# A change to a kernel

A Trainium2 kernel in raw Bass. Each change is traced through the code before it is run; then its result is given, and at the end why.

## The inputs

The reference program's inputs, by name, type and shape:

~~~text
x: float32 [32, 32, 128]
itok_B_0_63: int32 [32]
itok_B_0_2: int32 [32]
itok_B_0_7: int32 [32]
L0_cond_W: float32 [64, 128, 128]
L0_cond_b: float32 [64, 128]
L1_cond_W1: float32 [128, 32]
L1_cond_b1: float32 [32]
L1_cond_v: float32 [32]
L2_cond_weight: float32 [8, 128, 128]
L2_cond_bias: float32 [8, 128]
L3_cond_wi: float32 [512, 128]
L3_cond_wo: float32 [128, 512]
L3_cond_common_wi_a: float32 [16, 128]
L3_cond_common_wi_b: float32 [512, 16]
L3_cond_common_wo_a: float32 [16, 512]
L3_cond_common_wo_b: float32 [128, 16]
L3_cond_experts_wi_a: float32 [8, 16, 128]
L3_cond_experts_wi_b: float32 [8, 512, 16]
L3_cond_experts_wo_a: float32 [8, 16, 512]
L3_cond_experts_wo_b: float32 [8, 128, 16]
~~~

## The kernel

This version passes the check below. Parts that the changes do not touch are left out, as marked.

~~~python
from contextlib import ExitStack
import concourse.bass as bass
from concourse import mybir
F32 = mybir.dt.float32
F32R = mybir.dt.float32r
I32 = mybir.dt.int32
ALU = mybir.AluOpType
ACT = mybir.ActivationFunctionType
AX_X = mybir.AxisListType.X
P = 128
ALPHA = 2.0
NEG_INF = -1e30
def build_program(nc, x, cat_ids, type_ids, expert_ids, W0, b0, W1, b1, v, W2, b2, wi, wo,
                  cwi_a, cwi_b, cwo_a, cwo_b, ewi_a, ewi_b, ewo_a, ewo_b, out):
    B, S, D = x.shape
    NCAT = W0.shape[0]
    A = W1.shape[1]
    E = W2.shape[0]
    F = wi.shape[0]
    R = cwi_a.shape[0]
    Q = P // S
    NT = B // Q
    NG = NT // 2
    GB = 2 * Q
    HT = NT // 2
    HB = B // 2
    HN = HT * P
    NC = F // P
    assert D == P and S == 32 and A == 32 and E * R == P and HN == 512 and NT == 8 and NC == 4
    KB = NCAT + E
    DYN = 4
    PG = 2
    with ExitStack() as ctx:
        def sb(name, shape, dt=F32):
            return ctx.enter_context(nc.sbuf_tensor(name, shape, dt))
        def sem(name):
            return ctx.enter_context(nc.semaphore(name))
        bank = [ctx.enter_context(nc.psum_tensor(f"bank{i}", [P, 512], F32)) for i in range(8)]
        TURN = [bank[0], bank[1], bank[0], bank[1]]
        MIX = [bank[2], bank[3], bank[2], bank[2]]
        LOW2, OUT = bank[3], bank[4]
        RING = [bank[5], bank[6], bank[7]]
        ident = sb("ident", [P, P])
        quad = sb("quad", [P, Q, S])
# ... lines 45 to 48 left out
        krow = sb("krow", [KB, 1])
        oh_ids = sb("oh_ids", [KB, B], I32)
        oh_idf = sb("oh_idf", [KB, B])
        onehot = sb("onehot", [KB, NT, Q, S])
        ty_ids = sb("ty_ids", [P, B], I32)
# ... lines 54 to 67 left out
        ex_ids = sb("ex_ids", [P, B], I32)
        ex_f = sb("ex_f", [P, B])
        ex_off = sb("ex_off", [P, B])
        ex_le = sb("ex_le", [P, B])
        ex_mask = sb("ex_mask", [P, B])
        bias_rows = sb("bias_rows", [KB, 2 * D])
        w0_sb = sb("w0_sb", [P, B, D])
        w1_sb = sb("w1_sb", [P, A])
        b1_sb = sb("b1_sb", [P, 1])
        v_sb = sb("v_sb", [P, 1])
        v_blocks = sb("v_blocks", [P, Q, S])
        w2_nat = sb("w2_nat", [P, E, D])
        w2_t = sb("w2_t", [P, E, D])
        w2_sel = sb("w2_sel", [P, B, D])
        wi_nat = sb("wi_nat", [P, NC, D])
        wo_nat = sb("wo_nat", [P, P, NC])
        cwi_a_sb = sb("cwi_a_sb", [R, D])
        cwi_b_nat = sb("cwi_b_nat", [P, NC, R])
        cwo_a_sb = sb("cwo_a_sb", [R, P, NC])
        cwo_b_nat = sb("cwo_b_nat", [P, R])
        ewi_a_nat = sb("ewi_a_nat", [P, D])
# ... lines 89 to 91 left out
        ewo_b_nat = sb("ewo_b_nat", [P, E, R])
# ... lines 93 to 96 left out
        x0 = sb("x0", [P, NT, D])
        x0b = sb("x0b", [P, NT, D])
        b2tok = sb("b2tok", [P, NT, D])
        x0_t = sb("x0_t", [P, NT, P])
        x1 = sb("x1", [P, NT, D + 2])
        x1_t = sb("x1_t", [P, NT, P])
# ... lines 103 to 114 left out
        x3 = sb("x3", [P, NT, D])
# ... lines 116 to 122 left out
        mlp_t = [sb(f"mlp_t{h}", [P, HN]) for h in range(2)]
        out_sb = sb("out_sb", [P, NT, D])
        x_in = [sem(f"x_in{h}") for h in range(2)]
        w0_in = [sem(f"w0_in{g}") for g in range(NG)]
        w0_in_pool = [sem(f"w0_in_pool{g}") for g in range(NG)]
        oh_in, ty_in, ex_in, w1_in, b1_in, v_in, w2_in, bias_in = (sem(n) for n in (
            "oh_in", "ty_in", "ex_in", "w1_in", "b1_in", "v_in", "w2_in", "bias_in"))
        wi_in, wo_in, cwi_in, cwo_in, ewi_a_in, ewi_b_in, ewo_a_in, ewo_b_in = (sem(n) for n in (
            "wi_in", "wo_in", "cwi_in", "cwo_in", "ewi_a_in", "ewi_b_in", "ewo_a_in", "ewo_b_in"))
        out_done = sem("out_done")
        ident_zeroed, ident_ready, quad_step, quad_ready, rows_ready, bias_zeroed, ones_ready, x2b_ready = (
            sem(n) for n in ("ident_zeroed", "ident_ready", "quad_step", "quad_ready", "rows_ready",
                             "bias_zeroed", "ones_ready", "x2b_ready"))
        ewi_b_ready = sem("ewi_b_ready")
        x0_turned, x1_turned, x2_turned, x3_turned = (sem(f"x{k}_turned") for k in range(4))
        w2_turned, cb_turned, prep_turned, bias_spread = (sem(n) for n in (
# ... lines 139 to 141 left out
        low_done, hid_done, low2_done, mlp_done, mlp_turned = (sem(n) for n in (
            "low_done", "hid_done", "low2_done", "mlp_done", "mlp_turned"))
        x0_t_ready, x1_t_ready, x2_t_ready, x3_hi_ready = (sem(n) for n in (
            "x0_t_ready", "x1_t_ready", "x2_t_ready", "x3_hi_ready"))
        w2_t_act, w2_sel_act, prep_hi, b2tok_ready, attn_ready, exp_ready = (sem(n) for n in (
            "w2_t_act", "w2_sel_act", "prep_hi", "b2tok_ready", "attn_ready", "exp_ready"))
        low_hi_ready, hid_hi_ready, low2_hi_ready, mlp_copied = (sem(n) for n in (
            "low_hi_ready", "hid_hi_ready", "low2_hi_ready", "mlp_copied"))
        idf_ready, onehot_ready, ex_step, ex_ready, dist_step, dist_ready, ty_step, mask_step = (
            sem(n) for n in ("idf_ready", "onehot_ready", "ex_step", "ex_ready", "dist_step",
                             "dist_ready", "ty_step", "mask_step"))
        mask_ready, cnt_step, cnt_ready, v_ready, cb_ready, prep_lo, x0b_ready = (sem(n) for n in (
            "mask_ready", "cnt_step", "cnt_ready", "v_ready", "cb_ready", "prep_lo", "x0b_ready"))
        w2_t_dve, w2_sel_dve, x1_ready, masked, top_ready, below_ready, below_t_ready = (sem(n) for n in (
            "w2_t_dve", "w2_sel_dve", "x1_ready", "masked", "top_ready", "below_ready", "below_t_ready"))
        probs_ready, den_ready, rden_ready, x2_ready, x3_ready, x3_lo_ready = (sem(n) for n in (
            "probs_ready", "den_ready", "rden_ready", "x2_ready", "x3_ready", "x3_lo_ready"))
        hid_used = sem("hid_used")
        low_m, low_lo_ready, hid_lo_ready, low2_m, low2_lo_ready, out_ready = (sem(n) for n in (
            "low_m", "low_lo_ready", "hid_lo_ready", "low2_m", "low2_lo_ready", "out_ready"))
        def tiles(g):
            return slice(2 * g, 2 * g + 2)
        def group_bank(b, w=P):
            return b[:, 0:2 * w].rearrange("p (t n) -> p t n", t=2)
        x_tok = x.rearrange("b s d -> (b s) d").rearrange("(t p) d -> p t d", p=P)
        out_tok = out.rearrange("b s d -> (b s) d").rearrange("(t p) d -> p t d", p=P)
        cat_row = cat_ids.rearrange("(o b) -> o b", o=1)
        type_row = type_ids.rearrange("(o b) -> o b", o=1)
        expert_row = expert_ids.rearrange("(o b) -> o b", o=1)
        def gather_w0(eng, regs, b_first, n, landed):
            eng.load(regs[:n], cat_row[0:1, b_first:b_first + n])
            for k in range(n):
                cat = eng.snap(regs[k], min_val=0, max_val=NCAT - 1)
                b = b_first + k
                eng.dma_start(w0_sb[:, b, :], W0[bass.ds(cat, 1), :, :].rearrange("o d h -> (o d) h"))\
                   .then_inc(landed[b // GB], 16)
        block = ctx.enter_context(nc.Block())
        @block.sync
        def _(sp):
            regs = [sp.alloc_register(f"sp_cat{k}") for k in range(DYN)]
            sp.dma_start(x0[:, 0:HT, :], x_tok[:, 0:HT, :]).then_inc(x_in[0], 16)
            for g in range(NG):
                gather_w0(sp, regs, GB * g, 4, w0_in)
                gather_w0(sp, regs, GB * g + 4, GB - 4 - PG, w0_in)
                if g == 1:
                    sp.dma_start(x0[:, HT:NT, :], x_tok[:, HT:NT, :]).then_inc(x_in[1], 16)
                    sp.dma_start(wi_nat[:, :, :], wi.rearrange("(p c) d -> p c d", c=NC)).then_inc(wi_in, 16)
                    sp.dma_start(wo_nat[:, :, :], wo.rearrange("d (p c) -> d p c", c=NC)).then_inc(wo_in, 16)
            for h in range(2):
                sp.wait_ge(out_ready, h + 1)
                t = slice(HT * h, HT * h + HT)
                sp.dma_start(out_tok[:, t, :], out_sb[:, t, :]).then_inc(out_done, 16)
            sp.wait_ge(out_done, 32)
        @block.gpsimd
        def _(pool):
            regs = [pool.alloc_register(f"pool_cat{k}") for k in range(PG)]
            pool.memset(ident[:, :], 0.0).then_inc(ident_zeroed, 1)
            pool.wait_ge(ident_zeroed, 1)
            pool.affine_select(out=ident[:, :], in_=ident[:, :], compare_op=ALU.not_equal, fill=1.0, base=0,
                               pattern=[[-1, P]], channel_multiplier=1).then_inc(ident_ready, 1)
            gather_w0(pool, regs, GB - PG, PG, w0_in_pool)
            pool.memset(bias_rows[:, :], 0.0).then_inc(bias_zeroed, 1)
            pool.iota(prow[:, :], [[0, 1]], 0, channel_multiplier=1,
                      allow_small_or_imprecise_dtypes=True).then_inc(rows_ready, 1)
            pool.iota(krow[0:NCAT, :], [[0, 1]], 0, channel_multiplier=1,
                      allow_small_or_imprecise_dtypes=True).then_inc(rows_ready, 1)
            pool.wait_ge(rows_ready, 2)
            pool.iota(krow[NCAT:KB, :], [[0, 1]], 0, channel_multiplier=1,
                      allow_small_or_imprecise_dtypes=True).then_inc(rows_ready, 1)
            pool.wait_ge(rows_ready, 3)
            pool.iota(dist_all[:, :, :], [[S, Q], [1, S]], 0, channel_multiplier=-1,
                      allow_small_or_imprecise_dtypes=True).then_inc(rows_ready, 1)
            pool.memset(quad[:, :, :], 1.0).then_inc(quad_step, 1)
            pool.wait_ge(quad_step, 1)
            pool.affine_select(out=quad[:, :, :], in_=quad[:, :, :], compare_op=ALU.is_ge, fill=0.0, base=0,
                               pattern=[[-S, Q], [0, S]], channel_multiplier=1).then_inc(quad_step, 1)
            pool.wait_ge(quad_step, 2)
            pool.affine_select(out=quad[:, :, :], in_=quad[:, :, :], compare_op=ALU.is_ge, fill=0.0, base=S - 1,
                               pattern=[[S, Q], [0, S]], channel_multiplier=-1).then_inc(quad_ready, 1)
            pool.memset(x1[:, :, D:D + 2], 1.0).then_inc(ones_ready, 1)
            gather_w0(pool, regs, 2 * GB - PG, PG, w0_in_pool)
            pool.dma_start(ewi_b_nat[:, :, :, :], ewi_b.rearrange("e (p c) r -> p e c r", c=NC)).then_inc(ewi_b_in, 16)
            pool.dma_start(ewo_a_nat[:, :, :], ewo_a.rearrange("e r (p c) -> (e r) p c", c=NC)).then_inc(ewo_a_in, 16)
            pool.dma_start(ewo_b_nat[:, :, :], ewo_b.rearrange("e d r -> d e r")).then_inc(ewo_b_in, 16)
            pool.dma_start(cwo_a_sb[:, :, :], cwo_a.rearrange("r (p c) -> r p c", c=NC)).then_inc(cwo_in, 16)
            pool.dma_start(cwo_b_nat[:, :], cwo_b).then_inc(cwo_in, 16)
            for g in range(2, NG):
                gather_w0(pool, regs, GB * g + GB - PG, PG, w0_in_pool)
            pool.wait_ge(ewi_b_in, 16)
            pool.tensor_copy(ewi_b_sb[:, :, :, :].rearrange("p c e r -> p e c r"), ewi_b_nat[:, :, :, :])\
                .then_inc(ewi_b_ready, 1)
            for g in range(NG):
                pool.wait_ge(b2tok_ready, g + 1)
                pool.wait_ge(x2_ready, 2 * (g + 1))
                pool.tensor_tensor(x2b[:, tiles(g), :], x2[:, tiles(g), :], b2tok[:, tiles(g), :],
                                   ALU.add).then_inc(x2b_ready, 1)
        @block.tensor
        def _(pe):
# ... lines 240 to 255 left out
            def turn_w2(n, b):
                for k in range(4):
                    mm = pe.transpose(b[:, k * P:k * P + P], w2_nat[:, 4 * n + k, :], ident[:, :])
                mm.then_inc(w2_turned, 1)
# ... lines 260 to 264 left out
                                       w[:, Q * t + q, :], start=True, stop=True)
                mm.then_inc(done, 1)
            def layer0(g):
                pe.wait_ge(w0_in[g], 16 * (GB - PG))
                pe.wait_ge(w0_in_pool[g], 16 * PG)
                pe.wait_ge(x0_t_ready, g + 1)
                rows_times(x0_t, w0_sb, g, l0_done)
            def turn_x1(g):
                pe.wait_ge(x1_ready, g + 1)
                turn_x(x1, g, TURN[g], x1_turned)
# ... lines 275 to 294 left out
            def turn_x2(g):
                pe.wait_ge(x2_ready, 2 * (g + 1))
                turn_x(x2, g, TURN[g], x2_turned)
            def layer2(g):
                pe.wait_ge(x2_t_ready, g + 1)
                pe.wait_ge(w2_sel_act, (g + 1) * GB // 2)
                pe.wait_ge(w2_sel_dve, (g + 1) * GB // 2)
                rows_times(x2_t, w2_sel, g, l2_done)
            def turn_x3(g):
                pe.wait_ge(x3_ready, g + 1)
                turn_x(x3, g, TURN[g], x3_turned)
# ... lines 306 to 321 left out
            def low_rank(h):
                wait_ring(h, 0)
                pe.wait_ge(x3_hi_ready, 2 * (h + 1))
                pe.wait_ge(x3_lo_ready, 2 * (h + 1))
                three(ring(h, 0), "small", 0, half(x3_hi, h), half(x3_lo, h), True, True).then_inc(low_done, 1)
            def hidden_dense(h, c):
                wait_ring(h, c + 1)
                three(ring(h, c + 1), "wi", c, half(x3_hi, h), half(x3_lo, h), True, False)
# ... lines 330 to 342 left out
                    mm.then_inc(low2_done, 1)
            def out_dense(h, c):
                if c == 0 and h == 1:
                    pe.wait_ge(out_ready, 1)
                mm = three(OUT[:, :], "wo", c, hid_hi[c][:, :], hid_lo[c][:, :], c == 0, False)
                mm.then_inc(hid_used, 1)
            def out_expert(h):
                pe.wait_ge(low2_hi_ready, h + 1)
                pe.wait_ge(low2_lo_ready, h + 1)
                three(OUT[:, :], "small", 1, low_hi[1][h][:, :], low_lo[1][h][:, :], False, True)\
                    .then_inc(mlp_done, 1)
            def turn_mlp(h):
                pe.wait_ge(mlp_copied, h + 1)
                for k in range(HT):
                    mm = pe.transpose(OUT[:, k * P:k * P + P], mlp_t[h][:, k * P:k * P + P], ident[:, :])
                mm.then_inc(mlp_turned, 1)
            pe.wait_ge(ident_ready, 1)
            turn_x0(0, bank[5], 0)
            turn_x0(1, bank[4], 0)
            pe.wait_ge(w2_in, 16)
            turn_w2(0, bank[6])
            turn_w2(1, bank[7])
            pe.wait_ge(onehot_ready, 2)
            pe.wait_ge(bias_in, 32)
            spread_bias(0, bank[0])
            spread_bias(1, bank[1])
            layer0(0)
            pe.wait_ge(cwi_in, 32)
            pe.wait_ge(ewi_a_in, 16)
            pe.wait_ge(x0b_ready, 2)
            pe.wait_ge(b2tok_ready, 2)
            turn_x1(0)
            attn_product(0)
            layer0(1)
            pe.wait_ge(x0_t_ready, 2)
            for c in range(NC):
                mm = pe.transpose(bank[4][0:R, c * P:c * P + P], cwi_b_nat[:, c, :], ident[:, :])
            mm.then_inc(cb_turned, 1)
            score_product(0)
            turn_x1(1)
            attn_product(1)
            pe.wait_ge(x_in[1], 16)
            turn_x0(2, bank[5], 0)
            turn_x0(3, bank[5], 256)
            score_product(1)
            pe.wait_ge(wi_in, 16)
            pe.wait_ge(cb_ready, 1)
            pe.wait_ge(w2_t_act, 1)
            for c in range(NC):
                pe.matmul(bank[6][:, c * P:c * P + P], wi_nat[:, c, :], ident[:, :], start=True, stop=False)
                mm = pe.matmul(bank[6][:, c * P:c * P + P], cwi_a_sb[:, :], cb_t[:, c, :], start=False, stop=True)
            mm.then_inc(prep_turned, 1)
            pool_rows(0)
            pe.wait_ge(ewi_b_ready, 1)
            pe.wait_ge(w2_t_dve, 1)
            for c in range(NC):
                mm = pe.transpose(bank[7][:, c * P:c * P + P], ewi_b_sb[:, c, :, :].rearrange("p e r -> p (e r)"), ident[:, :])
            mm.then_inc(prep_turned, 1)
# ... lines 401 to 425 left out
            low_rank(0)
            hidden_dense(0, 0)
            hidden_dense(0, 1)
            pe.wait_ge(x3_lo_ready, 2)
            pe.wait_ge(onehot_ready, 2)
            spread_bias(2, bank[0])
            spread_bias(3, bank[1])
            layer0(2)
            hidden_low(0, 0)
            hidden_low(0, 1)
            pe.wait_ge(x1_ready, 3)
            layer0(3)
            hidden_dense(0, 2)
            hidden_low(0, 2)
            pe.wait_ge(x0b_ready, 4)
            pe.wait_ge(b2tok_ready, 4)
            turn_x1(2)
            out_low(0, 0)
            out_dense(0, 0)
            turn_x1(3)
            attn_product(2)
            hidden_dense(0, 3)
            hidden_low(0, 3)
            pe.wait_ge(attn_ready, 3)
            attn_product(3)
            out_low(0, 1)
            pe.wait_ge(attn_ready, 4)
            score_product(2)
            out_dense(0, 1)
            pe.wait_ge(masked, 3)
            score_product(3)
            out_low(0, 2)
            out_low(0, 3)
            pe.wait_ge(masked, 4)
            pool_rows(2)
            out_dense(0, 2)
            pe.wait_ge(x2_ready, 6)
            pool_rows(3)
            turn_x2(2)
            out_dense(0, 3)
            pe.wait_ge(x2_ready, 8)
            layer2(2)
            turn_x2(3)
            out_expert(0)
            pe.wait_ge(x3_ready, 3)
            layer2(3)
            turn_x3(2)
            turn_x3(3)
            turn_mlp(0)
            low_rank(1)
            for c in range(2):
                hidden_dense(1, c)
            for c in range(2):
                hidden_low(1, c)
            hidden_dense(1, 2)
            hidden_low(1, 2)
            out_low(1, 0)
            out_dense(1, 0)
            hidden_dense(1, 3)
            hidden_low(1, 3)
            out_low(1, 1)
            out_low(1, 2)
            out_dense(1, 1)
            out_low(1, 3)
            out_dense(1, 2)
            out_dense(1, 3)
            out_expert(1)
            turn_mlp(1)
        @block.scalar
        def _(act):
            regs = [act.alloc_register(f"act_ex{k}") for k in range(DYN)]
            def copy_turned(dst, b, g, col, turned, ready):
                act.wait_ge(turned, g + 1)
                act.copy(dst[:, tiles(g), :].rearrange("p t n -> p (t n)"), b[:, col:col + 2 * P]).then_inc(ready, 1)
# ... lines 500 to 505 left out
            def keep_b2(g, b):
                act.wait_ge(x0b_ready, g + 1)
                act.copy(b2tok[:, tiles(g), :], b[:, :].rearrange("p (t n) -> p t n", t=2)[:, :, D:2 * D])\
                   .then_inc(b2tok_ready, 1)
            def attn_tanh(g):
                act.wait_ge(attn_in, g + 1)
                act.activation(attn[:, tiles(g), :].rearrange("p t l -> p (t l)"), MIX[g][:, 0:2 * S], ACT.Tanh,
                               bias=b1_sb[:, :]).then_inc(attn_ready, 1)
            def exp_scores(g):
                act.wait_ge(below_t_ready, g + 1)
                act.activation(probs_t[:, tiles(g), :].rearrange("p t l -> p (t l)"),
                               below_t[:, tiles(g), :].rearrange("p t l -> p (t l)"), ACT.Exp).then_inc(exp_ready, 1)
# ... lines 518 to 526 left out
            def hidden_high(h, c):
                act.wait_ge(hid_done, 4 * h + c + 1)
                if h == 1:
                    act.wait_ge(hid_used, c + 1)
                act.activation(hid_hi[c][:, :], RING[(5 * h + c + 1) % 3][:, :], ACT.Relu).then_inc(hid_hi_ready, 1)
            def copy_mlp(h):
                act.wait_ge(mlp_done, h + 1)
                act.copy(mlp_t[h][:, :], OUT[:, :]).then_inc(mlp_copied, 1)
            act.dma_start(oh_ids[0:NCAT, :], cat_row.partition_broadcast(NCAT)).then_inc(oh_in, 16)
            act.dma_start(oh_ids[NCAT:KB, :], expert_row.partition_broadcast(E)).then_inc(oh_in, 16)
            act.dma_start(w2_nat[:, :, :], W2.rearrange("e o h -> o e h")).then_inc(w2_in, 16)
            act.wait_ge(bias_zeroed, 1)
            act.dma_start(bias_rows[0:NCAT, 0:D], b0).then_inc(bias_in, 16)
            act.dma_start(bias_rows[NCAT:KB, D:2 * D], b2).then_inc(bias_in, 16)
            act.dma_start(w1_sb[:, :], W1).then_inc(w1_in, 16)
            for q in range(Q):
                act.dma_start(b1_sb[q * S:q * S + S, :], b1.rearrange("(a o) -> a o", o=1)).then_inc(b1_in, 16)
                act.dma_start(v_sb[q * S:q * S + S, :], v.rearrange("(a o) -> a o", o=1)).then_inc(v_in, 16)
            act.dma_start(ty_ids[:, :], type_row.partition_broadcast(P)).then_inc(ty_in, 16)
            act.dma_start(ex_ids[:, :], expert_row.partition_broadcast(P)).then_inc(ex_in, 16)
            act.dma_start(cwi_a_sb[:, :], cwi_a).then_inc(cwi_in, 16)
            act.dma_start(cwi_b_nat[:, :, :], cwi_b.rearrange("(p c) r -> p c r", c=NC)).then_inc(cwi_in, 16)
            act.dma_start(ewi_a_nat[:, :], ewi_a.rearrange("e r d -> (e r) d")).then_inc(ewi_a_in, 16)
            copy_turned(x0_t, bank[5], 0, 0, x0_turned, x0_t_ready)
            copy_turned(x0_t, bank[4], 1, 0, x0_turned, x0_t_ready)
            act.wait_ge(w2_turned, 1)
            act.copy(w2_t[:, 0:4, :].rearrange("p e n -> p (e n)"), bank[6][:, :]).then_inc(w2_t_act, 1)
            keep_b2(0, bank[0])
            keep_b2(1, bank[1])
            act.wait_ge(w2_t_act, 1)
            act.wait_ge(w2_t_dve, 1)
            select_w2(0)
            copy_turned(x1_t, TURN[0], 0, 0, x1_turned, x1_t_ready)
            act.wait_ge(b1_in, 64)
            attn_tanh(0)
            select_w2(1)
            copy_turned(x1_t, TURN[1], 1, 0, x1_turned, x1_t_ready)
            attn_tanh(1)
            act.wait_ge(x0_turned, 4)
            copy_turned(x0_t, bank[5], 2, 0, x0_turned, x0_t_ready)
            copy_turned(x0_t, bank[5], 3, 256, x0_turned, x0_t_ready)
            exp_scores(0)
            prep_high(0, "wi", bank[6], NC * P)
            exp_scores(1)
# ... lines 571 to 578 left out
            select_w2(2)
            select_w2(3)
            low_high(0, 0, low_m, low_hi_ready)
            keep_b2(2, bank[0])
            keep_b2(3, bank[1])
            hidden_high(0, 0)
            hidden_high(0, 1)
            copy_turned(x1_t, TURN[2], 2, 0, x1_turned, x1_t_ready)
            hidden_high(0, 2)
            copy_turned(x1_t, TURN[3], 3, 0, x1_turned, x1_t_ready)
            attn_tanh(2)
            hidden_high(0, 3)
            attn_tanh(3)
            exp_scores(2)
            exp_scores(3)
            copy_turned(x2_t, TURN[2], 2, 0, x2_turned, x2_t_ready)
# ... lines 595 to 605 left out
        def _(dve):
# ... lines 607 to 675 left out
            def low_low(k, h, hi_ready, ready):
                dve.wait_ge(hi_ready, h + 1)
                dve.tensor_tensor(low_lo[k][h][:, :], low[k][h][:, :], low_hi[k][h][:, :].bitcast(F32), ALU.subtract)\
                   .then_inc(ready, 1)
# ... lines 680 to 682 left out
                                         in1=hid_hi[c][:, :].bitcast(F32), op0=ALU.max, op1=ALU.subtract)\
                   .then_inc(hid_lo_ready, 1)
            def finish(h):
                t = slice(HT * h, HT * h + HT)
                dve.wait_ge(mlp_turned, h + 1)
                dve.tensor_tensor(out_sb[:, t, :], OUT[:, :].rearrange("p (t n) -> p t n", t=HT), x3[:, t, :],
                                  ALU.add).then_inc(out_ready, 1)
            dve.wait_ge(oh_in, 32)
            dve.tensor_copy(oh_idf[:, :], oh_ids[:, :]).then_inc(idf_ready, 1)
            dve.wait_ge(idf_ready, 1)
            dve.wait_ge(rows_ready, 4)
            for h in range(2):
                dve.tensor_scalar(onehot[:, HT * h:HT * h + HT, :, :].rearrange("p t q s -> p (t q) s"),
                                  oh_idf[:, HB * h:HB * h + HB].unsqueeze(2).to_broadcast([KB, HB, S]),
                                  krow[:, :], None, ALU.is_equal).then_inc(onehot_ready, 1)
            add_b0(0, bank[0])
            add_b0(1, bank[1])
            dve.wait_ge(w2_turned, 2)
            dve.tensor_copy(w2_t[:, 4:8, :].rearrange("p e n -> p (e n)"), bank[7][:, :]).then_inc(w2_t_dve, 1)
            dve.wait_ge(quad_ready, 1)
            dve.wait_ge(v_in, 64)
            dve.tensor_scalar(v_blocks[:, :, :], quad[:, :, :], v_sb[:, :], None, ALU.mult).then_inc(v_ready, 1)
            dve.tensor_tensor(dist_own[:, :, :], dist_all[:, :, :], quad[:, :, :], ALU.mult).then_inc(dist_step, 1)
            dve.wait_ge(dist_step, 1)
            dve.tensor_reduce(dist[:, :], dist_own[:, :, :].rearrange("p q l -> p l q"), AX_X, ALU.add)\
               .then_inc(dist_ready, 1)
            dve.wait_ge(ty_in, 16)
            dve.tensor_copy(ty_f[:, :, :].rearrange("p t q -> p (t q)"), ty_ids[:, :]).then_inc(ty_step, 1)
            dve.wait_ge(ty_step, 1)
# ... lines 712 to 730 left out
            for n, part in enumerate((hide_a, hide_b, hide_c)):
                dve.tensor_tensor(part[:, :, :], is_ty[:, n, :].unsqueeze(2).to_broadcast([P, NT, S]),
                                  hide[:, n, :].unsqueeze(1).to_broadcast([P, NT, S]), ALU.mult).then_inc(mask_step, 1)
            dve.wait_ge(mask_step, 5)
            dve.tensor_tensor(hide_ab[:, :, :], hide_a[:, :, :], hide_b[:, :, :], ALU.add).then_inc(mask_step, 1)
            dve.wait_ge(mask_step, 7)
            dve.tensor_tensor(mask[:, :, :], hide_ab[:, :, :], hide_c[:, :, :], ALU.add).then_inc(mask_ready, 1)
            make_x1(0)
            dve.wait_ge(cnt_step, 2)
            dve.tensor_scalar(cnt_b[:, :], is_ty[:, 0, :], seen[:, 0:1], None, ALU.mult).then_inc(cnt_step, 1)
            dve.wait_ge(cnt_step, 3)
            dve.scalar_tensor_tensor(out=cnt_a[:, :], in0=is_ty[:, 1, :], scalar=seen[:, 1:2], in1=cnt_b[:, :],
# ... lines 743 to 750 left out
            dve.wait_ge(ex_step, 2)
            dve.tensor_scalar(ex_le[:, :], ex_off[:, :], 0.0, ALPHA, ALU.is_le, ALU.mult).then_inc(ex_step, 1)
            dve.wait_ge(ex_step, 3)
            dve.scalar_tensor_tensor(out=ex_mask[:, :], in0=ex_off[:, :], scalar=float(1 - R), in1=ex_le[:, :],
                                     op0=ALU.is_ge, op1=ALU.mult).then_inc(ex_ready, 1)
            dve.wait_ge(w2_t_act, 1)
            dve.wait_ge(w2_t_dve, 1)
            select_w2(0)
            make_x1(1)
            dve.wait_ge(cb_turned, 1)
            dve.tensor_scalar(cb_t[:, 0:NC, :].rearrange("r c n -> r (c n)"), bank[4][0:R, :], ALPHA, None, ALU.mult)\
               .then_inc(cb_ready, 1)
# ... lines 763 to 784 left out
            mask_low(0, 0, RING[0], low_done, low_m)
            select_w2(2)
            low_low(0, 0, low_hi_ready, low_lo_ready)
            add_b0(2, bank[0])
            add_b0(3, bank[1])
            make_x1(2)
            hidden_lo(0, 0)
            make_x1(3)
            hidden_lo(0, 1)
            select_w2(3)
            hidden_lo(0, 2)
            hidden_lo(0, 3)
            below_top(2)
            below_top(3)
            block_probs(2)
            block_probs(3)
# ... lines 801 to 805 left out
            make_x3(3)
            x3_low(2)
            x3_low(3)
            finish(0)
            mask_low(0, 1, RING[2], low_done, low_m)
            low_low(0, 1, low_hi_ready, low_lo_ready)
            for c in range(NC):
                hidden_lo(1, c)
            mask_low(1, 1, LOW2, low2_done, low2_m)
            low_low(1, 1, low2_hi_ready, low2_lo_ready)
            finish(1)
_INS = ["x", "itok_B_0_63", "itok_B_0_2", "itok_B_0_7", "L0_cond_W", "L0_cond_b", "L1_cond_W1", "L1_cond_b1",
# ... lines 818 to 820 left out
def kernel(**inputs):
# ... lines 822 to 827 left out
    for name in _INS:
        a = _np.ascontiguousarray(inputs[name])
        arrays[f"in_{name}_dram"] = a
        args.append(nc.dram_tensor(f"in_{name}_dram", a.shape, _mybir.dt.from_np(a.dtype), kind="ExternalInput").ap())
    shape = tuple(_np.shape(inputs["x"]))
    args.append(nc.dram_tensor("out_0_dram", shape, _mybir.dt.from_np(_np.dtype("float32")), kind="ExternalOutput").ap())
# ... lines 834 to 837 left out
~~~

## The check

Each version is built for the chip and then run in the instruction-level simulator with its race detector on. The run must end, and the outputs must be finite and agree with the reference within bounds. A version can fail by a data race, a semaphore race, a deadlock, NaN or inf, wrong values, a read of memory that it has not written, or a refusal by the build. The simulator fills memory that was never written with NaN and refuses most reads of bytes that still belong to an earlier tile. The race detector takes semaphore waits and drains, with what follows from them, as order. Queue order serves between TensorE's matmuls and transposes, except in the row-tile case below; on another engine it does not order a compute instruction's write after an earlier compute instruction's read, whatever the distance. It also counts as data races, when nothing orders them, two engines on one PSUM bank and 32-partition quadrant, reads included; two matmuls from different row tiles of one tiling mode into one bank and quadrant; and two Pool instructions in which different Q7 cores both read or both write the same 16 partitions, the cores being counted from each operand's start partition. A wait on an engine's compute instruction covers its earlier compute instructions. Most reads of SBUF or PSUM bytes last written under another tensor's name are refused, padding included.

## Change 1, to the kernel above

~~~diff
--- before.py
+++ after.py
@@ -36,6 +36,7 @@
         def sem(name):
             return ctx.enter_context(nc.semaphore(name))
         bank = [ctx.enter_context(nc.psum_tensor(f"bank{i}", [P, 512], F32)) for i in range(8)]
+        BIAS = [bank[0], bank[1], bank[3], bank[4]]
         TURN = [bank[0], bank[1], bank[0], bank[1]]
         MIX = [bank[2], bank[3], bank[2], bank[2]]
         LOW2, OUT = bank[3], bank[4]
@@ -70,6 +71,7 @@
         ex_off = sb("ex_off", [P, B])
         ex_le = sb("ex_le", [P, B])
         ex_mask = sb("ex_mask", [P, B])
+        warm = sb("warm", [1, 1])
         bias_rows = sb("bias_rows", [KB, 2 * D])
         w0_sb = sb("w0_sb", [P, B, D])
         w1_sb = sb("w1_sb", [P, A])
@@ -130,9 +132,10 @@
         wi_in, wo_in, cwi_in, cwo_in, ewi_a_in, ewi_b_in, ewo_a_in, ewo_b_in = (sem(n) for n in (
             "wi_in", "wo_in", "cwi_in", "cwo_in", "ewi_a_in", "ewi_b_in", "ewo_a_in", "ewo_b_in"))
         out_done = sem("out_done")
-        ident_zeroed, ident_ready, quad_step, quad_ready, rows_ready, bias_zeroed, ones_ready, x2b_ready = (
+        ident_zeroed, ident_ready, quad_step, quad_ready, rows_ready, ones_ready, x2b_ready = (
             sem(n) for n in ("ident_zeroed", "ident_ready", "quad_step", "quad_ready", "rows_ready",
-                             "bias_zeroed", "ones_ready", "x2b_ready"))
+                             "ones_ready", "x2b_ready"))
+        bias_zeroed, warm_done = sem("bias_zeroed"), sem("warm_done")
         ewi_b_ready = sem("ewi_b_ready")
         x0_turned, x1_turned, x2_turned, x3_turned = (sem(f"x{k}_turned") for k in range(4))
         w2_turned, cb_turned, prep_turned, bias_spread = (sem(n) for n in (
@@ -168,8 +171,8 @@
         cat_row = cat_ids.rearrange("(o b) -> o b", o=1)
         type_row = type_ids.rearrange("(o b) -> o b", o=1)
         expert_row = expert_ids.rearrange("(o b) -> o b", o=1)
-        def gather_w0(eng, regs, b_first, n, landed):
-            eng.load(regs[:n], cat_row[0:1, b_first:b_first + n])
+        def gather_w0(eng, regs, ids, b_first, n, landed):
+            eng.load(regs[:n], ids[0:1, b_first:b_first + n])
             for k in range(n):
                 cat = eng.snap(regs[k], min_val=0, max_val=NCAT - 1)
                 b = b_first + k
@@ -178,20 +181,22 @@
         block = ctx.enter_context(nc.Block())
         @block.sync
         def _(sp):
-            regs = [sp.alloc_register(f"sp_cat{k}") for k in range(DYN)]
+            regs = [sp.alloc_register(f"sp_cat{k}") for k in range(GB)]
+            sp.dma_start(oh_ids[0:NCAT, :], cat_row.partition_broadcast(NCAT)).then_inc(oh_in, 16)
             sp.dma_start(x0[:, 0:HT, :], x_tok[:, 0:HT, :]).then_inc(x_in[0], 16)
-            for g in range(NG):
-                gather_w0(sp, regs, GB * g, 4, w0_in)
-                gather_w0(sp, regs, GB * g + 4, GB - 4 - PG, w0_in)
-                if g == 1:
-                    sp.dma_start(x0[:, HT:NT, :], x_tok[:, HT:NT, :]).then_inc(x_in[1], 16)
-                    sp.dma_start(wi_nat[:, :, :], wi.rearrange("(p c) d -> p c d", c=NC)).then_inc(wi_in, 16)
-                    sp.dma_start(wo_nat[:, :, :], wo.rearrange("d (p c) -> d p c", c=NC)).then_inc(wo_in, 16)
+            gather_w0(sp, regs, cat_row, 0, GB - PG, w0_in)
+            sp.wait_ge(oh_in, 32)
+            gather_w0(sp, regs, oh_ids, GB, GB - PG, w0_in)
+            sp.dma_start(wi_nat[:, :, :], wi.rearrange("(p c) d -> p c d", c=NC)).then_inc(wi_in, 16)
+            sp.dma_start(wo_nat[:, :, :], wo.rearrange("d (p c) -> d p c", c=NC)).then_inc(wo_in, 16)
+            for g in range(2, NG):
+                gather_w0(sp, regs, oh_ids, GB * g, GB, w0_in)
             for h in range(2):
-                sp.wait_ge(out_ready, h + 1)
-                t = slice(HT * h, HT * h + HT)
-                sp.dma_start(out_tok[:, t, :], out_sb[:, t, :]).then_inc(out_done, 16)
-            sp.wait_ge(out_done, 32)
+                for k in range(2):
+                    g = 2 * h + k
+                    sp.wait_ge(out_ready, g + 1)
+                    sp.dma_start(out_tok[:, tiles(g), :], out_sb[:, tiles(g), :]).then_inc(out_done, 16)
+            sp.wait_ge(out_done, 16 * NG)
         @block.gpsimd
         def _(pool):
             regs = [pool.alloc_register(f"pool_cat{k}") for k in range(PG)]
@@ -199,16 +204,16 @@
             pool.wait_ge(ident_zeroed, 1)
             pool.affine_select(out=ident[:, :], in_=ident[:, :], compare_op=ALU.not_equal, fill=1.0, base=0,
                                pattern=[[-1, P]], channel_multiplier=1).then_inc(ident_ready, 1)
-            gather_w0(pool, regs, GB - PG, PG, w0_in_pool)
-            pool.memset(bias_rows[:, :], 0.0).then_inc(bias_zeroed, 1)
+            pool.iota(krow[0:NCAT, :], [[0, 1]], 0, channel_multiplier=1,
+                      allow_small_or_imprecise_dtypes=True).then_inc(rows_ready, 1)
+            pool.wait_ge(rows_ready, 1)
+            pool.iota(krow[NCAT:KB, :], [[0, 1]], 0, channel_multiplier=1,
+                      allow_small_or_imprecise_dtypes=True).then_inc(rows_ready, 1)
+            gather_w0(pool, regs, cat_row, GB - PG, PG, w0_in_pool)
+            pool.dma_start(x0[:, HT:NT, :], x_tok[:, HT:NT, :]).then_inc(x_in[1], 16)
+            pool.wait_ge(rows_ready, 2)
             pool.iota(prow[:, :], [[0, 1]], 0, channel_multiplier=1,
                       allow_small_or_imprecise_dtypes=True).then_inc(rows_ready, 1)
-            pool.iota(krow[0:NCAT, :], [[0, 1]], 0, channel_multiplier=1,
-                      allow_small_or_imprecise_dtypes=True).then_inc(rows_ready, 1)
-            pool.wait_ge(rows_ready, 2)
-            pool.iota(krow[NCAT:KB, :], [[0, 1]], 0, channel_multiplier=1,
-                      allow_small_or_imprecise_dtypes=True).then_inc(rows_ready, 1)
-            pool.wait_ge(rows_ready, 3)
             pool.iota(dist_all[:, :, :], [[S, Q], [1, S]], 0, channel_multiplier=-1,
                       allow_small_or_imprecise_dtypes=True).then_inc(rows_ready, 1)
             pool.memset(quad[:, :, :], 1.0).then_inc(quad_step, 1)
@@ -218,15 +223,17 @@
             pool.wait_ge(quad_step, 2)
             pool.affine_select(out=quad[:, :, :], in_=quad[:, :, :], compare_op=ALU.is_ge, fill=0.0, base=S - 1,
                                pattern=[[S, Q], [0, S]], channel_multiplier=-1).then_inc(quad_ready, 1)
-            pool.memset(x1[:, :, D:D + 2], 1.0).then_inc(ones_ready, 1)
-            gather_w0(pool, regs, 2 * GB - PG, PG, w0_in_pool)
+            gather_w0(pool, regs, cat_row, 2 * GB - PG, PG, w0_in_pool)
+            pool.dma_start(w2_nat[:, :, :], W2.rearrange("e o h -> o e h")).then_inc(w2_in, 16)
             pool.dma_start(ewi_b_nat[:, :, :, :], ewi_b.rearrange("e (p c) r -> p e c r", c=NC)).then_inc(ewi_b_in, 16)
+            pool.dma_start(cwi_b_nat[:, :, :], cwi_b.rearrange("(p c) r -> p c r", c=NC)).then_inc(cwi_in, 16)
+            pool.dma_start(cwi_a_sb[:, :], cwi_a).then_inc(cwi_in, 16)
+            pool.dma_start(ewo_b_nat[:, :, :], ewo_b.rearrange("e d r -> d e r")).then_inc(ewo_b_in, 16)
+            pool.dma_start(ewi_a_nat[:, :], ewi_a.rearrange("e r d -> (e r) d")).then_inc(ewi_a_in, 16)
+            pool.dma_start(cwo_b_nat[:, :], cwo_b).then_inc(cwo_in, 16)
             pool.dma_start(ewo_a_nat[:, :, :], ewo_a.rearrange("e r (p c) -> (e r) p c", c=NC)).then_inc(ewo_a_in, 16)
-            pool.dma_start(ewo_b_nat[:, :, :], ewo_b.rearrange("e d r -> d e r")).then_inc(ewo_b_in, 16)
             pool.dma_start(cwo_a_sb[:, :, :], cwo_a.rearrange("r (p c) -> r p c", c=NC)).then_inc(cwo_in, 16)
-            pool.dma_start(cwo_b_nat[:, :], cwo_b).then_inc(cwo_in, 16)
-            for g in range(2, NG):
-                gather_w0(pool, regs, GB * g + GB - PG, PG, w0_in_pool)
+            pool.dma_start(ex_ids[:, :], expert_row.partition_broadcast(P)).then_inc(ex_in, 16)
             pool.wait_ge(ewi_b_in, 16)
             pool.tensor_copy(ewi_b_sb[:, :, :, :].rearrange("p c e r -> p e c r"), ewi_b_nat[:, :, :, :])\
                 .then_inc(ewi_b_ready, 1)
@@ -265,8 +272,11 @@
                                        w[:, Q * t + q, :], start=True, stop=True)
                 mm.then_inc(done, 1)
             def layer0(g):
-                pe.wait_ge(w0_in[g], 16 * (GB - PG))
-                pe.wait_ge(w0_in_pool[g], 16 * PG)
+                if g < 2:
+                    pe.wait_ge(w0_in[g], 16 * (GB - PG))
+                    pe.wait_ge(w0_in_pool[g], 16 * PG)
+                else:
+                    pe.wait_ge(w0_in[g], 16 * GB)
                 pe.wait_ge(x0_t_ready, g + 1)
                 rows_times(x0_t, w0_sb, g, l0_done)
             def turn_x1(g):
@@ -343,7 +353,7 @@
                     mm.then_inc(low2_done, 1)
             def out_dense(h, c):
                 if c == 0 and h == 1:
-                    pe.wait_ge(out_ready, 1)
+                    pe.wait_ge(mlp_copied, 2)
                 mm = three(OUT[:, :], "wo", c, hid_hi[c][:, :], hid_lo[c][:, :], c == 0, False)
                 mm.then_inc(hid_used, 1)
             def out_expert(h):
@@ -352,49 +362,55 @@
                 three(OUT[:, :], "small", 1, low_hi[1][h][:, :], low_lo[1][h][:, :], False, True)\
                     .then_inc(mlp_done, 1)
             def turn_mlp(h):
-                pe.wait_ge(mlp_copied, h + 1)
-                for k in range(HT):
-                    mm = pe.transpose(OUT[:, k * P:k * P + P], mlp_t[h][:, k * P:k * P + P], ident[:, :])
-                mm.then_inc(mlp_turned, 1)
+                pe.wait_ge(x3_lo_ready, NG)
+                for g in (2 * h, 2 * h + 1):
+                    pe.wait_ge(mlp_copied, g + 1)
+                    if h == 1:
+                        pe.wait_ge(out_ready, g - 1)
+                    for k in range(2):
+                        t = 2 * (g % 2) + k
+                        mm = pe.transpose(TURN[g][:, k * P:k * P + P], mlp_t[h][:, t * P:t * P + P], ident[:, :])
+                    mm.then_inc(mlp_turned, 1)
             pe.wait_ge(ident_ready, 1)
             turn_x0(0, bank[5], 0)
-            turn_x0(1, bank[4], 0)
-            pe.wait_ge(w2_in, 16)
-            turn_w2(0, bank[6])
-            turn_w2(1, bank[7])
+            turn_x0(1, bank[6], 0)
             pe.wait_ge(onehot_ready, 2)
             pe.wait_ge(bias_in, 32)
-            spread_bias(0, bank[0])
-            spread_bias(1, bank[1])
+            for g, b in enumerate(BIAS):
+                spread_bias(g, b)
+            pe.wait_ge(x0_t_ready, 1)
+            turn_x0(2, bank[5], 0)
+            turn_x0(3, bank[5], 256)
             layer0(0)
+            pe.wait_ge(w2_in, 16)
+            pe.wait_ge(x0_t_ready, 2)
+            turn_w2(0, bank[7])
+            turn_w2(1, bank[6])
+            pe.wait_ge(x0b_ready, 4)
+            pe.wait_ge(b2tok_ready, 4)
+            turn_x1(0)
+            pe.wait_ge(w1_in, 16)
+            attn_product(0)
+            layer0(1)
             pe.wait_ge(cwi_in, 32)
             pe.wait_ge(ewi_a_in, 16)
-            pe.wait_ge(x0b_ready, 2)
-            pe.wait_ge(b2tok_ready, 2)
-            turn_x1(0)
-            attn_product(0)
-            layer0(1)
-            pe.wait_ge(x0_t_ready, 2)
             for c in range(NC):
                 mm = pe.transpose(bank[4][0:R, c * P:c * P + P], cwi_b_nat[:, c, :], ident[:, :])
             mm.then_inc(cb_turned, 1)
             score_product(0)
             turn_x1(1)
             attn_product(1)
-            pe.wait_ge(x_in[1], 16)
-            turn_x0(2, bank[5], 0)
-            turn_x0(3, bank[5], 256)
             score_product(1)
             pe.wait_ge(wi_in, 16)
             pe.wait_ge(cb_ready, 1)
-            pe.wait_ge(w2_t_act, 1)
+            pe.wait_ge(w2_t_dve, 1)
             for c in range(NC):
                 pe.matmul(bank[6][:, c * P:c * P + P], wi_nat[:, c, :], ident[:, :], start=True, stop=False)
                 mm = pe.matmul(bank[6][:, c * P:c * P + P], cwi_a_sb[:, :], cb_t[:, c, :], start=False, stop=True)
             mm.then_inc(prep_turned, 1)
             pool_rows(0)
             pe.wait_ge(ewi_b_ready, 1)
-            pe.wait_ge(w2_t_dve, 1)
+            pe.wait_ge(w2_t_act, 1)
             for c in range(NC):
                 mm = pe.transpose(bank[7][:, c * P:c * P + P], ewi_b_sb[:, c, :, :].rearrange("p e r -> p (e r)"), ident[:, :])
             mm.then_inc(prep_turned, 1)
@@ -426,69 +442,60 @@
             low_rank(0)
             hidden_dense(0, 0)
             hidden_dense(0, 1)
-            pe.wait_ge(x3_lo_ready, 2)
-            pe.wait_ge(onehot_ready, 2)
-            spread_bias(2, bank[0])
-            spread_bias(3, bank[1])
+            hidden_dense(0, 2)
             layer0(2)
             hidden_low(0, 0)
-            hidden_low(0, 1)
             pe.wait_ge(x1_ready, 3)
             layer0(3)
-            hidden_dense(0, 2)
+            hidden_low(0, 1)
+            pe.wait_ge(x3_lo_ready, 2)
+            turn_x1(2)
             hidden_low(0, 2)
-            pe.wait_ge(x0b_ready, 4)
-            pe.wait_ge(b2tok_ready, 4)
-            turn_x1(2)
-            out_low(0, 0)
-            out_dense(0, 0)
             turn_x1(3)
             attn_product(2)
-            hidden_dense(0, 3)
-            hidden_low(0, 3)
+            out_low(0, 0)
             pe.wait_ge(attn_ready, 3)
             attn_product(3)
-            out_low(0, 1)
+            out_dense(0, 0)
             pe.wait_ge(attn_ready, 4)
             score_product(2)
-            out_dense(0, 1)
+            hidden_dense(0, 3)
             pe.wait_ge(masked, 3)
             score_product(3)
+            hidden_low(0, 3)
+            out_low(0, 1)
             out_low(0, 2)
-            out_low(0, 3)
             pe.wait_ge(masked, 4)
             pool_rows(2)
-            out_dense(0, 2)
+            out_low(0, 3)
+            out_dense(0, 1)
             pe.wait_ge(x2_ready, 6)
             pool_rows(3)
             turn_x2(2)
-            out_dense(0, 3)
+            out_dense(0, 2)
             pe.wait_ge(x2_ready, 8)
             layer2(2)
             turn_x2(3)
-            out_expert(0)
+            out_dense(0, 3)
             pe.wait_ge(x3_ready, 3)
             layer2(3)
             turn_x3(2)
+            out_expert(0)
             turn_x3(3)
+            low_rank(1)
+            for c in range(3):
+                hidden_dense(1, c)
             turn_mlp(0)
-            low_rank(1)
-            for c in range(2):
-                hidden_dense(1, c)
-            for c in range(2):
+            for c in range(3):
                 hidden_low(1, c)
-            hidden_dense(1, 2)
-            hidden_low(1, 2)
             out_low(1, 0)
             out_dense(1, 0)
             hidden_dense(1, 3)
             hidden_low(1, 3)
-            out_low(1, 1)
-            out_low(1, 2)
-            out_dense(1, 1)
-            out_low(1, 3)
-            out_dense(1, 2)
-            out_dense(1, 3)
+            for c in range(1, NC):
+                out_low(1, c)
+            for c in range(1, NC):
+                out_dense(1, c)
             out_expert(1)
             turn_mlp(1)
         @block.scalar
@@ -531,40 +538,37 @@
                 act.activation(hid_hi[c][:, :], RING[(5 * h + c + 1) % 3][:, :], ACT.Relu).then_inc(hid_hi_ready, 1)
             def copy_mlp(h):
                 act.wait_ge(mlp_done, h + 1)
-                act.copy(mlp_t[h][:, :], OUT[:, :]).then_inc(mlp_copied, 1)
-            act.dma_start(oh_ids[0:NCAT, :], cat_row.partition_broadcast(NCAT)).then_inc(oh_in, 16)
+                for k in range(2):
+                    c = slice(2 * P * k, 2 * P * (k + 1))
+                    act.copy(mlp_t[h][:, c], OUT[:, c]).then_inc(mlp_copied, 1)
+            act.wait_ge(bias_zeroed, 1)
+            act.activation(warm[:, :], bias_rows[0:1, 0:1], ACT.Exp).then_inc(warm_done, 1)
+            act.dma_start(bias_rows[0:NCAT, 0:D], b0).then_inc(bias_in, 16)
             act.dma_start(oh_ids[NCAT:KB, :], expert_row.partition_broadcast(E)).then_inc(oh_in, 16)
-            act.dma_start(w2_nat[:, :, :], W2.rearrange("e o h -> o e h")).then_inc(w2_in, 16)
-            act.wait_ge(bias_zeroed, 1)
-            act.dma_start(bias_rows[0:NCAT, 0:D], b0).then_inc(bias_in, 16)
             act.dma_start(bias_rows[NCAT:KB, D:2 * D], b2).then_inc(bias_in, 16)
+            act.dma_start(ty_ids[:, :], type_row.partition_broadcast(P)).then_inc(ty_in, 16)
             act.dma_start(w1_sb[:, :], W1).then_inc(w1_in, 16)
             for q in range(Q):
                 act.dma_start(b1_sb[q * S:q * S + S, :], b1.rearrange("(a o) -> a o", o=1)).then_inc(b1_in, 16)
                 act.dma_start(v_sb[q * S:q * S + S, :], v.rearrange("(a o) -> a o", o=1)).then_inc(v_in, 16)
-            act.dma_start(ty_ids[:, :], type_row.partition_broadcast(P)).then_inc(ty_in, 16)
-            act.dma_start(ex_ids[:, :], expert_row.partition_broadcast(P)).then_inc(ex_in, 16)
-            act.dma_start(cwi_a_sb[:, :], cwi_a).then_inc(cwi_in, 16)
-            act.dma_start(cwi_b_nat[:, :, :], cwi_b.rearrange("(p c) r -> p c r", c=NC)).then_inc(cwi_in, 16)
-            act.dma_start(ewi_a_nat[:, :], ewi_a.rearrange("e r d -> (e r) d")).then_inc(ewi_a_in, 16)
             copy_turned(x0_t, bank[5], 0, 0, x0_turned, x0_t_ready)
-            copy_turned(x0_t, bank[4], 1, 0, x0_turned, x0_t_ready)
+            copy_turned(x0_t, bank[6], 1, 0, x0_turned, x0_t_ready)
+            for g, b in enumerate(BIAS):
+                keep_b2(g, b)
+            act.wait_ge(x0_turned, 4)
+            copy_turned(x0_t, bank[5], 2, 0, x0_turned, x0_t_ready)
+            copy_turned(x0_t, bank[5], 3, 256, x0_turned, x0_t_ready)
             act.wait_ge(w2_turned, 1)
-            act.copy(w2_t[:, 0:4, :].rearrange("p e n -> p (e n)"), bank[6][:, :]).then_inc(w2_t_act, 1)
-            keep_b2(0, bank[0])
-            keep_b2(1, bank[1])
+            act.copy(w2_t[:, 0:4, :].rearrange("p e n -> p (e n)"), bank[7][:, :]).then_inc(w2_t_act, 1)
+            copy_turned(x1_t, TURN[0], 0, 0, x1_turned, x1_t_ready)
             act.wait_ge(w2_t_act, 1)
             act.wait_ge(w2_t_dve, 1)
             select_w2(0)
-            copy_turned(x1_t, TURN[0], 0, 0, x1_turned, x1_t_ready)
             act.wait_ge(b1_in, 64)
             attn_tanh(0)
             select_w2(1)
             copy_turned(x1_t, TURN[1], 1, 0, x1_turned, x1_t_ready)
             attn_tanh(1)
-            act.wait_ge(x0_turned, 4)
-            copy_turned(x0_t, bank[5], 2, 0, x0_turned, x0_t_ready)
-            copy_turned(x0_t, bank[5], 3, 256, x0_turned, x0_t_ready)
             exp_scores(0)
             prep_high(0, "wi", bank[6], NC * P)
             exp_scores(1)
@@ -579,8 +583,6 @@
             select_w2(2)
             select_w2(3)
             low_high(0, 0, low_m, low_hi_ready)
-            keep_b2(2, bank[0])
-            keep_b2(3, bank[1])
             hidden_high(0, 0)
             hidden_high(0, 1)
             copy_turned(x1_t, TURN[2], 2, 0, x1_turned, x1_t_ready)
@@ -683,25 +685,24 @@
                                          in1=hid_hi[c][:, :].bitcast(F32), op0=ALU.max, op1=ALU.subtract)\
                    .then_inc(hid_lo_ready, 1)
             def finish(h):
-                t = slice(HT * h, HT * h + HT)
-                dve.wait_ge(mlp_turned, h + 1)
-                dve.tensor_tensor(out_sb[:, t, :], OUT[:, :].rearrange("p (t n) -> p t n", t=HT), x3[:, t, :],
-                                  ALU.add).then_inc(out_ready, 1)
+                for g in (2 * h, 2 * h + 1):
+                    dve.wait_ge(mlp_turned, g + 1)
+                    dve.tensor_tensor(out_sb[:, tiles(g), :], group_bank(TURN[g]), x3[:, tiles(g), :],
+                                      ALU.add).then_inc(out_ready, 1)
+            dve.memset(bias_rows[:, :], 0.0).then_inc(bias_zeroed, 1)
+            dve.memset(x1[:, :, D:D + 2], 1.0).then_inc(ones_ready, 1)
             dve.wait_ge(oh_in, 32)
             dve.tensor_copy(oh_idf[:, :], oh_ids[:, :]).then_inc(idf_ready, 1)
             dve.wait_ge(idf_ready, 1)
-            dve.wait_ge(rows_ready, 4)
+            dve.wait_ge(rows_ready, 2)
             for h in range(2):
                 dve.tensor_scalar(onehot[:, HT * h:HT * h + HT, :, :].rearrange("p t q s -> p (t q) s"),
                                   oh_idf[:, HB * h:HB * h + HB].unsqueeze(2).to_broadcast([KB, HB, S]),
                                   krow[:, :], None, ALU.is_equal).then_inc(onehot_ready, 1)
-            add_b0(0, bank[0])
-            add_b0(1, bank[1])
-            dve.wait_ge(w2_turned, 2)
-            dve.tensor_copy(w2_t[:, 4:8, :].rearrange("p e n -> p (e n)"), bank[7][:, :]).then_inc(w2_t_dve, 1)
+            for g, b in enumerate(BIAS):
+                add_b0(g, b)
+            dve.wait_ge(rows_ready, 4)
             dve.wait_ge(quad_ready, 1)
-            dve.wait_ge(v_in, 64)
-            dve.tensor_scalar(v_blocks[:, :, :], quad[:, :, :], v_sb[:, :], None, ALU.mult).then_inc(v_ready, 1)
             dve.tensor_tensor(dist_own[:, :, :], dist_all[:, :, :], quad[:, :, :], ALU.mult).then_inc(dist_step, 1)
             dve.wait_ge(dist_step, 1)
             dve.tensor_reduce(dist[:, :], dist_own[:, :, :].rearrange("p q l -> p l q"), AX_X, ALU.add)\
@@ -735,6 +736,8 @@
             dve.tensor_tensor(hide_ab[:, :, :], hide_a[:, :, :], hide_b[:, :, :], ALU.add).then_inc(mask_step, 1)
             dve.wait_ge(mask_step, 7)
             dve.tensor_tensor(mask[:, :, :], hide_ab[:, :, :], hide_c[:, :, :], ALU.add).then_inc(mask_ready, 1)
+            dve.wait_ge(v_in, 64)
+            dve.tensor_scalar(v_blocks[:, :, :], quad[:, :, :], v_sb[:, :], None, ALU.mult).then_inc(v_ready, 1)
             make_x1(0)
             dve.wait_ge(cnt_step, 2)
             dve.tensor_scalar(cnt_b[:, :], is_ty[:, 0, :], seen[:, 0:1], None, ALU.mult).then_inc(cnt_step, 1)
@@ -753,10 +756,12 @@
             dve.wait_ge(ex_step, 3)
             dve.scalar_tensor_tensor(out=ex_mask[:, :], in0=ex_off[:, :], scalar=float(1 - R), in1=ex_le[:, :],
                                      op0=ALU.is_ge, op1=ALU.mult).then_inc(ex_ready, 1)
+            dve.wait_ge(w2_turned, 2)
+            dve.tensor_copy(w2_t[:, 4:8, :].rearrange("p e n -> p (e n)"), bank[6][:, :]).then_inc(w2_t_dve, 1)
+            make_x1(1)
             dve.wait_ge(w2_t_act, 1)
             dve.wait_ge(w2_t_dve, 1)
             select_w2(0)
-            make_x1(1)
             dve.wait_ge(cb_turned, 1)
             dve.tensor_scalar(cb_t[:, 0:NC, :].rearrange("r c n -> r (c n)"), bank[4][0:R, :], ALPHA, None, ALU.mult)\
                .then_inc(cb_ready, 1)
@@ -785,8 +790,6 @@
             mask_low(0, 0, RING[0], low_done, low_m)
             select_w2(2)
             low_low(0, 0, low_hi_ready, low_lo_ready)
-            add_b0(2, bank[0])
-            add_b0(3, bank[1])
             make_x1(2)
             hidden_lo(0, 0)
             make_x1(3)
@@ -806,9 +809,9 @@
             make_x3(3)
             x3_low(2)
             x3_low(3)
-            finish(0)
             mask_low(0, 1, RING[2], low_done, low_m)
             low_low(0, 1, low_hi_ready, low_lo_ready)
+            finish(0)
             for c in range(NC):
                 hidden_lo(1, c)
             mask_low(1, 1, LOW2, low2_done, low2_m)
~~~

### Trace

1. The hunks in order.
- `BIAS` names banks 0, 1, 3, 4, and `warm` is a [1,1] SBUF tensor.
- Semaphores: `bias_zeroed` is redeclared and `warm_done` is new.
- `gather_w0` takes its id source as an argument.
- SP: 8 registers, the category row of `oh_ids`, one x half, gathers from `oh_ids`, and output by group.
- Pool: iotas reordered, the other x half, more weight loads, and no bias or ones memset.
- PE: `layer0` counts, `out_dense` wait, `turn_mlp` into `TURN`, four early bias spreads, reordered second half.
- ACT: `copy_mlp` in two parts, the warm-up `Exp`, fewer DMAs, reordered copies.
- DVE: two memsets, `finish` by group, moved `add_b0`, `v_blocks`, `w2_t`, `select_w2` and `mask_low`.

2. Does SP read `oh_ids` before it lands? The gather for group 1 follows `sp.wait_ge(oh_in, 32)`. Two DMAs each add 16, one from SP (rows 0 to NCAT) and one from ACT (rows NCAT to KB). 32 needs both in full, so row 0 has landed. Group 0 loads from `cat_row`. The later loads use 6, 8 and 8 registers of the 8 allocated. The full-count wait closes the question.

3. Do the gather counts agree? GB = 8 and PG = 2. Groups 0 and 1: SP gives 6 increments of 16, which is 96, and Pool gives 2, which is 32; `layer0` waits for 96 and 32. Groups 2 and 3: SP gives 8, which is 128, and the wait is `16 * GB` = 128. The counts match.

4. Are the Pool iotas ordered? `krow[0:NCAT]` raises `rows_ready` to 1. The wait for 1 precedes `krow[NCAT:KB]`, which starts at a later partition and so maps cores differently. That wait covers the earlier `ident` select too. The wait for 2 precedes `prow`, and `dist_all` starts at partition 0 as `prow` does, with the same core mapping. DVE waits for 2 before using `krow` and for 4 before `dist_all`. Only the two `krow` iotas can make 2, since `prow` follows a wait for 2.

5. Who zeroes `bias_rows`? DVE now does: `dve.memset(bias_rows[:, :], 0.0).then_inc(bias_zeroed, 1)`. ACT begins with `act.wait_ge(bias_zeroed, 1)`, so the warm-up read and both bias DMAs come after the memset. The read is of written bytes, and Exp of 0 is 1, finite.

6. What orders the bytes around the warm-up? The ACT queue holds, in order:
- `act.wait_ge(bias_zeroed, 1)`
- `act.activation(warm[:, :], bias_rows[0:1, 0:1], ACT.Exp).then_inc(warm_done, 1)`
- `act.dma_start(bias_rows[0:NCAT, 0:D], b0).then_inc(bias_in, 16)`

The activation reads partition 0, bytes 0 to 3 of `bias_rows`. The DMA writes partitions 0 to NCAT-1, columns 0 to 127, which includes those 4 bytes. Is there a wait on `warm_done` between them? None is printed there, and no printed line waits on `warm_done` at all. `bias_zeroed` was met before the activation began, so it says nothing about the activation's end.

7. Could the shared queue order the read before the write? The Trainium skill's PSUM page separates engine instructions from work the sequencer does itself, and says the sequencer waits only for earlier instructions to be dispatched, not completed. The DMA is started by ACT's sequencer and its data moves on the DMA engines, so the activation may still be pending, for instance behind a table load. The check takes semaphore waits and drains, with what follows from them, as order, and none is printed between these two. The pair stands unordered on every schedule: a write-after-read race on `bias_rows[0, 0]`.

8. Does another semaphore close it indirectly? The DMA needs only the ACT queue position. `oh_in`, `bias_in` and `x0_turned` are consumed later and cannot delay this DMA. The finding holds.

9. Is the bias and x0 start free of cycles? PE turns x0 tiles into banks 5 and 6, spreads bias into 0, 1, 3, 4, then waits `x0_t_ready` 1 before reusing bank 5. ACT copies banks 5 and 6 and then keeps b2 after `x0b_ready`, which DVE's `add_b0` supplies. ACT reads bank 5 again only after `x0_turned` 4, so PE is done there. PE reuses bank 6 for `turn_w2(1)` after `x0_t_ready` 2. It waits `x0b_ready` 4 and `b2tok_ready` 4 before `turn_x1(0)` touches bank 0, and the cb transposes in bank 4 come after that. The body of `rows_times` is partly left out, so `layer0(0)`'s bank is not judged.

10. Does the new finish wait properly? `copy_mlp(0)` gives `mlp_copied` 1 and 2. `turn_mlp(0)` needs `x3_lo_ready` 4 and then 1 and 2. `out_dense(1, 0)` waits for 2, so OUT is fully copied before it is rewritten. For h = 1, groups 2 and 3 wait for `out_ready` 1 and 2, which free banks 0 and 1. Each `finish` adds two to `out_ready`, and SP waits 1 to 4 and then `out_done` 64. These agree.

11. Is the reordered tail a deadlock? `hidden_dense(1, 2)` uses ring (5 + 3) % 3 = 2, where `low_rank(1)` wrote. DVE's `mask_low(0, 1, RING[2], ...)` now precedes `finish(0)`, so the slot can empty before `turn_mlp(0)`. ACT's order around `copy_mlp(0)` and the body of `wait_ring` are left out and not judged.

12. Moved loads: `ex_ids`, `w2_nat`, `cwi_a_sb`, `cwi_b_nat` and `ewi_a_nat` keep their semaphores and totals on Pool's queue; the printed waits `w2_in` 16, `cwi_in` 32 and `ewi_a_in` 16 still match. The `x1` ones move to DVE with `ones_ready`, and its printed columns are D to D+1.

13. Weighing: the only fault found is the unordered pair of steps 6 and 7, present on every schedule and among ACT's first instructions. The other printed waits count out. The forecast is a reported data race between the warm-up activation's read of `bias_rows` and the DMA of `b0` into it.

Verdict before the run: it fails with a data race (chance of passing: 5 in 100).

### Result

The version failed with a data race.

~~~text
RaceCondition: Single-core race (core 0)
WRITE(bias_rows) without proper synchronization with prior op READ(bias_rows) which is Activation instruction #1, but this WRITE is only synchronized with Activation instructions through #0. The current op is SDMA packets on HWDGE queue of Activation (qActDynamicHW) engines 0,1,2,3,4,5,6,7,8,9,10,11,12,13,14,15 (#0 on engine 0).
Prior Instruction I-783 : ACT Activation wait:S[bias_zeroed]>=1 out=[dt.float32@warm_set:[[1, 1], [1, 1]]] in=[dt.float32@bias_rows_set:[[256, 1], [1, 1]], 0, 1, 0] func=ActivationFunctionType.Exp  update:S[warm_done]++1
Current Instruction I-784 : ACT DMACopy out=[dt.float32@bias_rows_set:[[256, 64], [1, 128]]] in=[dt.float32@in_L0_cond_b_dram_set:[[128, 64], [1, 128]]] queue=qActDynamicHW mode=Copy oob_is_err=True cce_op=AluOpType.bypass single_packet=False ant_dge_precooked=False  update:S[bias_in]+=16
~~~

## Trying a fix

Steps 6 and 7 found it: I-783, Activation #1, reads `bias_rows[0:1, 0:1]`; DMA I-784 overwrites it, synchronized only through #0. Reading row 0, column `D` needs no wait: neither bias DMA writes there. PE's `hidden_low(0, 3)` also moves ahead of waits likely circular with it.

~~~diff
--- before.py
+++ after.py
@@ -458,10 +458,10 @@
             attn_product(3)
             out_dense(0, 0)
+            hidden_dense(0, 3)
+            hidden_low(0, 3)
             pe.wait_ge(attn_ready, 4)
             score_product(2)
-            hidden_dense(0, 3)
             pe.wait_ge(masked, 3)
             score_product(3)
-            hidden_low(0, 3)
             out_low(0, 1)
             out_low(0, 2)
@@ -543,5 +543,5 @@
                     act.copy(mlp_t[h][:, c], OUT[:, c]).then_inc(mlp_copied, 1)
             act.wait_ge(bias_zeroed, 1)
-            act.activation(warm[:, :], bias_rows[0:1, 0:1], ACT.Exp).then_inc(warm_done, 1)
+            act.activation(warm[:, :], bias_rows[0:1, D:D + 1], ACT.Exp).then_inc(warm_done, 1)
             act.dma_start(bias_rows[0:NCAT, 0:D], b0).then_inc(bias_in, 16)
             act.dma_start(oh_ids[NCAT:KB, :], expert_row.partition_broadcast(E)).then_inc(oh_in, 16)
~~~

The memset zeroes column `D` of row 0 and no DMA rewrites it, so the early `Exp` has no later writer. ACT runs `hidden_high(0, 3)` before `attn_tanh(3)`; PE waited for `attn_ready` 4 before the chunk feeding it, a hidden deadlock. DVE's `hidden_lo(0, 3)` before `below_top(2)` likely closes a second cycle through `masked`. The PE move breaks both. Left-out ring and bank waits remain the risk. Chance of passing: 80 in 100.

The patched version passed the check.

The pass confirms that the pair is gone: `Exp` reads row 0, column `D`, which neither bias DMA writes, so the patch cures the fault for the check and keeps the early warm-up (not run on a chip). The PE move gives up score products ahead of chunk 3. No run tested it alone, and "a hidden deadlock" is unproven: the increments of `hid_done`, and of `masked` for the second cycle, stand on left-out lines.

## Why change 1 failed

The rule comes from the check and the printed message: outside TensorE, queue order does not order a write, here a DMA's, after an earlier compute instruction's read. Before the change nothing read `bias_rows` ahead of its DMAs: Pool's memset was the only earlier printed access, and `act.wait_ge(bias_zeroed, 1)` ordered the DMAs after it.

Were the write to land before the read, it could change only the value in `warm`, which no printed line reads. The `b0` data lands either way, so by the code a chip's outputs would not be harmed (not run).

On a chip. Only the checker objects to this; by the code and the pages no harm to the result on a chip follows (not run).

The trace in hindsight. The forecast was right, and steps 6 and 7 decided it. Step 11 looked only at the tail for a deadlock, and step 13's "The other printed waits count out" leaves out the middle of PE's list: PE waits for `attn_ready` 4 before `hidden_dense(0, 3)`, while ACT puts `hidden_high(0, 3)`, which waits for `hid_done` 4, before `attn_tanh(3)`. That is likely a cycle, but not a certain one, as the increments of `hid_done` are left out. The failing run stopped before it could show one, and the patched version, which moves those lines, passed. Step 9 leaves the bank of `layer0(0)` open and step 11 `wait_ring`; the patched version passed the check with both unchanged.

To carry over. When a compute instruction is added that borrows a buffer as a dummy input, check whether each later write of those bytes, even a DMA issued from the same engine's queue, is ordered after that read by a wait or drain that covers it; outside TensorE the queue alone does not order the two.
